# A change to a kernel

A Trainium2 kernel in raw Bass. Each change is traced through the code before it is run; then its result is given, and at the end why.

## The inputs

From the reference program:

~~~python
kernel_name = 'mk_adj_ffn_d1_adj_r2_4bbfe2'
~~~

The reference program's inputs, by name, type and shape:

~~~text
x: float32 [16, 512, 128]
adj: float32 [16, 512, 512]
L0_gnn_gamma: float32 [128]
L0_gnn_beta: float32 [128]
L0_gnn_W_self: float32 [128, 128]
L0_gnn_W_neigh: float32 [128, 128]
L0_ffn_Wg: float32 [128, 8]
L0_ffn_bg: float32 [8]
L0_ffn_bias: float32 [8]
L0_ffn_W1: float32 [8, 128, 256]
L0_ffn_b1: float32 [8, 256]
L0_ffn_W2: float32 [8, 256, 128]
L0_ffn_b2: float32 [8, 128]
~~~

## The kernel

This version passes the check below. Parts that the changes do not touch are left out, as marked.

~~~python
from contextlib import ExitStack
import concourse.bass as bass
from concourse import mybir
F32 = mybir.dt.float32
BF16 = mybir.dt.bfloat16
F16 = mybir.dt.float16
I32 = mybir.dt.int32
ALU = mybir.AluOpType
ACT = mybir.ActivationFunctionType
AX_X = mybir.AxisListType.X
RMAX = bass.bass_isa.ReduceOp.max
P = 128
EPS = 1e-5
def gnn_moe_kernel(nc, x, adj, gamma, beta, w_self, w_neigh, w_gate, b_gate, bias_gate, w1, b1, w2, b2, out):
    B, N, D = x.shape
    E, _, H = w1.shape
    T = N // P
    HC = H // P
    TOKENS = B * N
    PAIRS = [(a, b) for a in range(E) for b in range(a + 1, E)]
    NPAIR = len(PAIRS)
    REGION = TOKENS + P
    DUMMY = NPAIR * REGION
    FULL = TOKENS // P
    TILES = FULL + NPAIR
    ROW = D + 8
    MEAN, RSTD, WA, TOKEN = D, D + 1, D + 2, D + 4
    SKIPPED = 1 << 20
    TURNS = B // 2
    assert N == T * P == 512 and D == P and E == 8 and B % 2 == 0 and HC == 2
    sorted_rows = nc.dram_tensor("sorted_rows", (DUMMY + P, ROW), F32, kind="Internal").ap()
    b1_parts = nc.dram_tensor("b1_parts", (3, E * H), BF16, kind="Internal").ap()
    b2_parts = nc.dram_tensor("b2_parts", (3, E * D), BF16, kind="Internal").ap()
    x_v = x.rearrange("b (t p) d -> b p t d", p=P)
    adj_v = adj.rearrange("b (t p) j -> b p t j", p=P)
    out_rows = out.rearrange("b n d -> (b n) d")
    with ExitStack() as ctx:
        def sb(name, shape, dt=F32):
            return ctx.enter_context(nc.sbuf_tensor(name, shape, dt))
        def pair_of(name, shape, dt=F32):
            return [sb(f"{name}{i}", shape, dt) for i in range(2)]
        def bank(name):
            return ctx.enter_context(nc.psum_tensor(name, [P, 512], F32))
        def sem(name):
            return ctx.enter_context(nc.semaphore(name))
        def sem2(name):
            return [sem(f"{name}{i}") for i in range(2)]
        ident = sb("ident", [P, P])
        ones_bf = sb("ones_bf", [P, P], BF16)
        before = sb("before", [P, P], BF16)
# ... lines 51 to 53 left out
        zero_i = sb("zero_i", [P, 1], I32)
# ... lines 55 to 76 left out
        b_all = sb("b_all", [P, E, H + D], BF16)
# ... lines 78 to 93 left out
        def view(dims):
            lo = used[0]
            used[0] += dims[0] * dims[1]
            assert used[0] <= TILES * ROW
            return shared[:, lo:used[0]].rearrange("p (a b) -> p a b", a=dims[0])
# ... lines 99 to 137 left out
        slot = pair_of("slot", [P, T], I32)
# ... lines 139 to 152 left out
        ones_pair = sb("ones_pair", [P, NPAIR])
        rest_of = sb("rest_of", [P, NPAIR])
        rest_row = sb("rest_row", [P, NPAIR])
        table = sb("table", [1, 3, P], I32)
        pad_row = sb("pad_row", [1, NPAIR], I32)
        token = pair_of("token", [P, 1], I32)
        w_two = pair_of("w_two", [P, 2, 4, H], F16)
        b_two = pair_of("b_two", [P, 2, H + D], BF16)
        tn = pair_of("tn", [P, D])
        th = pair_of("th", [P, P], F16)
        tl = pair_of("tl", [P, P], F16)
        hh = pair_of("hh", [P, 2 * HC * P], F16)
        hl = pair_of("hl", [P, 2 * HC * P], F16)
        ya = pair_of("ya", [P, D])
        yb = pair_of("yb", [P, D])
        yo = pair_of("yo", [P, D])
        bank_a = [bank("bank_a0"), bank("bank_a1")]
        bank_x = bank("bank_x")
        bank_z = bank("bank_z")
# ... lines 172 to 180 left out
        scattered = sem2("scattered")
        bias_out, bias_placed = sem("bias_out"), sem("bias_placed")
        pads_out = sem("pads_out")
        tile_loaded = [sem(f"tile_loaded{i}") for i in range(2)]
        stored = sem2("stored")
        pool_c, dve_c, act_c, peak_ready = sem("pool_c"), sem("dve_c"), sem("act_c"), sem("peak_ready")
        var_ready, y_ready = sem("var_ready"), sem("y_ready")
        u_ready, ug_ready, xn_ready = sem("u_ready"), sem("ug_ready"), sem("xn_ready")
# ... lines 189 to 202 left out
        count_made, tab_steps, tab_ready, tab_t, tab_row = (
            sem("count_made"), sem("tab_steps"), sem("tab_ready"), sem("tab_t"), sem("tab_row"))
        w_placed, b_placed = sem("w_placed"), sem("b_placed")
        tn_ready, t_made, th_ready, tl_ready = sem("tn_ready"), sem("t_made"), sem("th_ready"), sem("tl_ready")
        h_made, hh_ready, hl_ready = sem("h_made"), sem("hh_ready"), sem("hl_ready")
        y_made, ya_ready, yb_ready, yo_ready = sem("y_made"), sem("ya_ready"), sem("yb_ready"), sem("yo_ready")
        class graph:
            def __init__(self, n, turn, par):
                self.n, self.turn, self.par = n, turn, par
        def pipeline(eng, count, stages, step, between=None):
            def at(i):
                return graph(i, i // 2, i % 2) if 0 <= i < count else None
            peeled = 2 * ((stages + 2) // 2)
            for i in range(peeled):
                step(*[at(i - j) for j in range(stages)])
                if between:
                    between(i)
            with eng.Fori(peeled // 2, count // 2) as turn:
                for par in range(2):
                    step(*[graph(turn * 2 + (par - j), turn + (par - j) // 2, (par - j) % 2)
                           for j in range(stages)])
            for i in range(count, count + stages - 1):
                step(*[at(i - j) for j in range(stages)])
        def after(eng, signal, value):
            if not isinstance(value, int) or value > 0:
                eng.wait_ge(signal, value)
        def apart(eng, met, signal, value):
            if not isinstance(value, int):
                value = eng.to_reg(value)
            eng.wait_ge(*met)
            eng.wait_ge(signal, value)
        class Steps:
            def __init__(self, eng, own, n, per):
                self.eng, self.own, self.base, self.per, self.n = eng, own, n * per, per, 0
            def then(self, ins, met=None):
                self.n += 1
                assert self.n <= self.per
                ins.then_inc(self.own, 1)
                if met:
                    apart(self.eng, met, self.own, self.base + self.n)
                else:
                    self.eng.wait_ge(self.own, self.base + self.n)
            def close(self):
                assert self.n == self.per, (self.n, self.per)
        def each(ap, n):
            return ap.unsqueeze(2).broadcast_to([P, T, n])
        def per_tile(ap, n):
            return ap.unsqueeze(1).broadcast_to([P, T, n])
        LOADS = 11
        POOL_BLANK, POOL_ALL = 6, 19
        DVE_GATE, DVE_PEAK, DVE_BIAS, DVE_ALL = 2, 4, 4 + 12, 4 + 12 + 2
        ACT_W = 2
        block = ctx.enter_context(nc.Block())
        @block.sync
        def _(sp_e):
            def load_graph(g):
                after(sp_e, adj_t_made, T * (g.n - 1))
                after(sp_e, deg_ready, g.n - 1)
                sp_e.dma_start(adj_s[g.par][:], adj_v[g.n]).then_inc(adj_in[g.par], 16)
                after(sp_e, u_ready, g.n - 1)
                sp_e.dma_start(x_s[g.par][:], x_v[g.n]).then_inc(x_in[g.par], 16)
                after(sp_e, x1_ready, g.n - 1)
                sp_e.dma_start(xr_s[g.par][:], x_v[g.n]).then_inc(xr_in[g.par], 16)
            def load_rest(i):
                if i == 0:
                    for dst, src in ((gamma_b[:], gamma.partition_broadcast(P)), (beta_b[:], beta.partition_broadcast(P)),
                                     (w_self_s[:], w_self), (w_neigh_s[:], w_neigh), (w_gate_s[:], w_gate),
                                     (gate_row[:, 0, :], b_gate.unsqueeze(0)),
                                     (gate_row[:, 1, :], bias_gate.unsqueeze(0))):
                        sp_e.dma_start(dst, src).then_inc(consts_in, 16)
                if i == 1:
                    b1_v = b1.rearrange("e h -> (e h)").rearrange("(p c) -> p c", p=P)
                    b2_v = b2.rearrange("e d -> (e d)").rearrange("(p c) -> p c", p=P)
                    for dst, src in ((w1f[:], w1.rearrange("e d h -> d e h")),
                                     (w2f[:], w2.rearrange("e (c h) d -> h e c d", h=P)),
                                     (bv[:, 0:NB1], b1_v), (bv[:, NB1:NB1 + NB2], b2_v)):
                        sp_e.dma_start(dst, src).then_inc(weights_in, 16)
                    sp_e.wait_ge(pool_c, POOL_BLANK)
                    sp_e.dma_start(sorted_rows[DUMMY:DUMMY + P, :], blank_rows[:]).then_inc(pads_out, 16)
            pipeline(sp_e, B, 1, load_graph, load_rest)
            sp_e.wait_ge(pool_c, POOL_ALL)
            sp_e.wait_ge(dve_c, DVE_BIAS)
            sp_e.dma_start(b1_parts.rearrange("s (p c) -> p s c", p=P), bpart[:, :, 0:NB1]).then_inc(bias_out, 16)
            sp_e.dma_start(b2_parts.rearrange("s (p c) -> p s c", p=P), bpart[:, :, NB1:NB1 + NB2]).then_inc(bias_out, 16)
            sp_e.wait_ge(bias_out, 16 * 2)
            sp_e.dma_start(b_all[0:3, :, 0:H], b1_parts.rearrange("s (e h) -> s e h", e=E)).then_inc(bias_placed, 16)
            sp_e.dma_start(b_all[0:3, :, H:H + D], b2_parts.rearrange("s (e h) -> s e h", e=E)).then_inc(bias_placed, 16)
            sp_e.wait_ge(tab_ready, 2)
            for par in range(2):
                sp_e.wait_ge(scattered[par], 16 * T * TURNS)
            sp_e.wait_ge(pads_out, 16)
            def load_tile(g):
                row = sp_e.value_load(table[0:1, 0, bass.ds(g.n, 1)], min_val=0, max_val=DUMMY)
                after(sp_e, tile_loaded[g.par], 16 * g.turn)
                sp_e.wait_ge(tab_ready, 2)
                sp_e.dma_start(rows_in[:, bass.ds(g.n, 1), :].rearrange("p a d -> p (a d)"),
                               sorted_rows[bass.ds(row, P), :]).then_inc(tile_loaded[g.par], 16)
            def pad(q):
                row = sp_e.value_load(pad_row[0:1, bass.ds(q, 1)], min_val=0, max_val=DUMMY)
                sp_e.dma_start(sorted_rows[bass.ds(row, P), :], blank_rows[:]).then_inc(pads_out, 16)
            for par in range(2):
                load_tile(graph(par, 0, par))
            with sp_e.Fori(1, FULL // 2) as turn:
                for par in range(2):
                    load_tile(graph(turn * 2 + par, turn, par))
            with sp_e.Fori(0, NPAIR) as q:
                pad(q)
            sp_e.wait_ge(pads_out, 16 * (NPAIR + 1))
            with sp_e.Fori(FULL // 2, TILES // 2) as turn:
                for par in range(2):
                    load_tile(graph(turn * 2 + par, turn, par))
            for par in range(2):
                sp_e.wait_ge(stored[par], 16 * (TILES // 2))
        @block.gpsimd
        def _(pool):
            count = [0]
            def made(ins, wait=False):
                count[0] += 1
                ins.then_inc(pool_c, 1)
                if wait:
                    pool.wait_ge(pool_c, count[0])
            made(pool.memset(ident[:], 0.0), True)
            made(pool.affine_select(out=ident[:], in_=ident[:], compare_op=ALU.not_equal, fill=1.0, base=0,
# ... lines 326 to 365 left out
            def affine(g):
                pool.wait_ge(u_ready, g.n + 1)
                after(pool, xn_t_made, g.n - 1)
                after(pool, sxn_ready, g.n - 1)
                pool.tensor_tensor(xn_s[g.par][:], u_s[g.par][:], per_tile(gamma_b[:], D),
                                   ALU.mult).then_inc(ug_ready, 1)
                pool.wait_ge(ug_ready, g.n + 1)
                pool.tensor_tensor(xn_s[g.par][:], xn_s[g.par][:], per_tile(beta_b[:], D),
                                   ALU.add).then_inc(xn_ready, 1)
# ... lines 375 to 403 left out
            def graphs(g1, g2, g3):
                if g1:
                    affine(g1)
                if g2:
                    residual(g2)
                if g3:
                    weights(g3)
                    scatter(g3)
            def between(i):
                constants(i)
                if i == 1:
                    pool.wait_ge(dve_c, DVE_PEAK)
                    pool.partition_all_reduce(peak_all[:], peak2[:], P, RMAX).then_inc(peak_ready, 1)
            pool.wait_ge(consts_in, 16 * 7)
            pipeline(pool, B, 3, graphs, between)
            def finish(g):
                pool.wait_ge(yb_ready, g.n + 1)
                after(pool, stored[g.par], 16 * g.turn)
                pool.wait_ge(pool_c, POOL_ALL)
                row = rows_in[:, bass.ds(g.n, 1), :].rearrange("p a d -> p (a d)")
                pool.tensor_tensor(yo[g.par][:], yb[g.par][:], row[:, 0:D], ALU.add)
                pool.tensor_tensor(token[g.par][:], row[:, TOKEN:TOKEN + 1].bitcast(I32), zero_i[:],
                                   ALU.add).then_inc(yo_ready, 1)
                apart(pool, (pool_c, POOL_ALL), yo_ready, g.n + 1)
                pool.indirect_dma_start(
                    out_rows, bass.IndirectOffsetOnAxis(ap=token[g.par][:], axis=0),
                    yo[g.par][:], None, bounds_check=TOKENS - 1, oob_is_err=False).then_inc(stored[g.par], 16)
            pipeline(pool, TILES, 4, lambda g1, g2, g3, g4: g4 and finish(g4))
        @block.scalar
        def _(act):
            act.preload_act_table_set("natural_log_exp_and_others")
            def root(dst, src, n):
                act.activation(dst[1], src, ACT.Ln).then_inc(n[0], 1)
                act.wait_ge(n[0], n[1])
                return act.activation(dst[0], dst[1], ACT.Exp, scale=-0.5)
            def first_guess(g):
                act.wait_ge(var_ready, g.n + 1)
                r = rs[g.par]
                root((r[:, 1, :], r[:, 2, :]), r[:, 0, :], (act1, g.n + 1)).then_inc(y_ready, 1)
            def sum_rows(g):
                act.wait_ge(adj_in[g.par], 16 * (g.turn + 1))
                after(act, sxn_ready, g.n - 1)
                for t in range(T):
                    last = act.activation(junk[:, t, :], adj_s[g.par][:, t, :], ACT.Copy,
                                          accum_out=deg[g.par][:, 0, t:t + 1])
                last.then_inc(deg_ready, 1)
            def evacuate(g, t):
                act.wait_ge(adj_t_made, T * g.n + t + 1)
                if t == 0:
                    after(act, z_made, g.n - 1)
                act.activation(adj_t[g.par][:, t, :], bank_a[t % 2][:], ACT.Copy,
                               accum_out=deg[g.par][:, 1, t:t + 1]).then_inc(adj_t_ready, 1)
            def degree_guess(g):
                act.wait_ge(degc_ready, g.n + 1)
                d = deg_w[g.par]
                root((d[:, 0], d[:, 1]), deg_c[g.par][:], (act2, g.n + 1)).then_inc(degy_ready, 1)
            def xn_out(g):
                act.wait_ge(xn_t_made, g.n + 1)
                after(act, p_made, g.n - 1)
                act.activation(xn_t[g.par][:], bank_x[:], ACT.Copy).then_inc(xn_t_ready, 1)
            def p_out(g):
                act.wait_ge(p_made, g.n + 1)
                after(act, pre_ready, g.n - 1)
                act.activation(p_s[g.par][:], bank_p[:], ACT.Copy).then_inc(p_ready, 1)
            def softplus(g):
                act.wait_ge(pre_ready, g.n + 1)
                after(act, x1_ready, g.n - 1)
                act.activation(pre_c[g.par][:], pre_c[g.par][:], ACT.Exp).then_inc(act3, 1)
                act.wait_ge(act3, g.n + 1)
                act.activation(sp[g.par][:].rearrange("p t d -> p (t d)"), pre_c[g.par][:], ACT.Ln, bias=1.0).then_inc(lg_ready, 1)
            def second_guess(g):
                act.wait_ge(var2_ready, g.n + 1)
                r = rs2[g.par]
                root((r[:, 1, :], r[:, 2, :]), r[:, 0, :], (act4, g.n + 1)).then_inc(y2_ready, 1)
            def x2_out(g):
                act.wait_ge(x2_t_made, g.n + 1)
                act.activation(x2_t[g.par][:], bank_x[:], ACT.Copy).then_inc(x2_t_ready, 1)
            def gate_exp(g):
                act.wait_ge(gap_ready, g.n + 1)
                after(act, scattered[g.par], 16 * T * g.turn)
                act.activation(e4[g.par][:], m4[g.par][:, 4, :], ACT.Exp).then_inc(e_ready, 1)
            def graphs(g1, g2, g3):
# ... lines 486 to 503 left out
                if g2:
                    softplus(g2)
                    second_guess(g2)
            def between(i):
                if i == 2:
                    act.wait_ge(weights_in, 16 * 4)
                    act.wait_ge(dve_c, DVE_BIAS)
                    act.activation(w_all[:, :, 0, :], w1f[:], ACT.Copy,
                                   scale=scale_f[:, 0:1]).then_inc(act_c, 1)
                    act.activation(w_all[:, :, 2, :], w2f[:].rearrange("p e c d -> p e (c d)"), ACT.Copy,
                                   scale=scale_f[:, 1:2]).then_inc(act_c, 1)
            pipeline(act, B, 3, graphs, between)
            def place_biases(g):
                two = [act.value_load(table[0:1, c, bass.ds(g.n, 1)], min_val=0, max_val=E - 1) for c in (1, 2)]
                after(act, y_made, g.n - 1)
                for k, e in enumerate(two):
                    ins = act.activation(b_two[g.par][:, k], b_all[:, bass.ds(e, 1), :].rearrange("p e h -> p (e h)"), ACT.Copy)
                ins.then_inc(b_placed, 1)
            def lead_x(g):
                act.wait_ge(t_made, g.n + 1)
                act.activation(th[g.par][:], bank_t[g.par][:, 0:P], ACT.Copy).then_inc(th_ready, 1)
            def lead_h(g):
                act.wait_ge(h_made, g.n + 1)
                after(act, y_made, g.n - 1)
                act.activation(hh[g.par][:], bank_h[g.par][:], ACT.Relu).then_inc(hh_ready, 1)
            def first_expert(g):
                act.wait_ge(y_made, g.n + 1)
                after(act, yb_ready, g.n - 1)
                act.wait_ge(dve_c, DVE_ALL)
                row = rows_in[:, bass.ds(g.n, 1), :].rearrange("p a d -> p (a d)")
                act.activation(ya[g.par][:], bank_y[g.par][:, 0:D], ACT.Copy,
                               scale=row[:, WA:WA + 1]).then_inc(ya_ready, 1)
            def tiles(g1, g2, g3, g4):
                if g2:
                    lead_x(g2)
                if g4:
                    first_expert(g4)
                if g2:
                    place_biases(g2)
                if g3:
                    lead_h(g3)
            act.wait_ge(tab_ready, 2)
            act.wait_ge(bias_placed, 16 * 2)
            pipeline(act, TILES, 4, tiles)
        @block.vector
        def _(dve):
            count = [0]
            def made(ins, wait=True):
                count[0] += 1
                ins.then_inc(dve_c, 1)
                if wait:
                    dve.wait_ge(dve_c, count[0])
            def newton(s, r, arg, y, t1, t2, dst):
                s.then(dve.scalar_tensor_tensor(out=t1, in0=y, scalar=-0.5, in1=arg, op0=ALU.mult, op1=ALU.mult))
                s.then(dve.tensor_tensor(t2, t1, y, ALU.mult))
                s.then(dve.scalar_tensor_tensor(out=dst, in0=t2, scalar=1.5, in1=y, op0=ALU.add, op1=ALU.mult))
# ... lines 560 to 582 left out
            def degrees(g):
                dve.wait_ge(deg_ready, g.n + 1)
                dve.wait_ge(adj_t_ready, T * (g.n + 1))
                dve.tensor_scalar(deg_c[g.par][:], deg[g.par][:], 1e-18, None, ALU.max).then_inc(degc_ready, 1)
# ... lines 587 to 600 left out
            def z_out(g):
                dve.wait_ge(z_made, g.n + 1)
                after(dve, g_made, g.n - 1)
                dve.tensor_copy(z_t[g.par][:, 0, :], bank_z[:]).then_inc(z_ready, 1)
# ... lines 605 to 617 left out
            def soft(g):
                dve.wait_ge(lg_ready, g.n + 1)
                soft_s = sp[g.par][:].rearrange("p t d -> p (t d)")
                dve.tensor_tensor(soft_s, soft_s, pre[g.par][:], ALU.max).then_inc(sp_ready, 1)
# ... lines 622 to 671 left out
            def place(g):
                i = g.par
                dve.wait_ge(rank_made, g.n + 1)
                s = Steps(dve, dve8, g.n, 2)
                s.then(dve.tensor_tensor(picked[i][:], rank_p, pick[i][:], ALU.mult))
                s.then(dve.tensor_reduce(slot_f[i][:], picked[i][:], AX_X, ALU.add))
                s.close()
                dve.tensor_copy(slot[i][:], slot_f[i][:]).then_inc(slot_ready, 1)
# ... lines 680 to 700 left out
            def between(i):
                if i == 0:
                    dve.wait_ge(weights_in, 16 * 4)
                    dve.tensor_reduce(peak[:, 1:2], bv[:, 0:NB1], AX_X, ALU.max, apply_absolute_value=True)
                    dve.tensor_reduce(peak2[:, 1:2], w2f[:].rearrange("p e c d -> p (e c d)"), AX_X, ALU.max,
                                      apply_absolute_value=True)
                    made(dve.tensor_reduce(peak[:, 0:1], w1f[:].rearrange("p e h -> p (e h)"), AX_X, ALU.max,
                                           apply_absolute_value=True))
                    made(dve.tensor_tensor(peak2[:, 0:1], peak[:, 0:1], peak[:, 1:2], ALU.max))
                    assert count[0] == DVE_PEAK
                if i == 1:
                    dve.wait_ge(peak_ready, 1)
                    made(dve.tensor_scalar(peak_c[:], peak_all[:], 1e-30, None, ALU.max))
                    made(dve.tensor_scalar(expo[:], peak_c[:].bitcast(I32), 0x7F800000, None, ALU.bitwise_and))
                    made(dve.tensor_scalar(scale_f[:].bitcast(I32), expo[:], -1.0, float(261 << 23), ALU.mult, ALU.add))
                    made(dve.tensor_scalar(inv_f[:].bitcast(I32), expo[:], float(7 << 23), None, ALU.subtract))
                    made(dve.tensor_tensor(scale12[:], scale_f[:, 0:1], scale_f[:, 1:2], ALU.mult))
                    made(dve.tensor_tensor(inv12[:], inv_f[:, 0:1], inv_f[:, 1:2], ALU.mult))
                    dve.tensor_scalar(brest[:, 0, 0:NB1], bv[:, 0:NB1], scale_f[:, 0:1], None, ALU.mult)
                    made(dve.tensor_scalar(brest[:, 0, NB1:NB1 + NB2], bv[:, NB1:NB1 + NB2], scale12[:], None, ALU.mult))
                    made(dve.tensor_copy(bpart[:, 0, :], brest[:, 0, :]))
                    made(dve.tensor_tensor(brest[:, 1, :], brest[:, 0, :], bpart[:, 0, :], ALU.subtract))
                    made(dve.tensor_copy(bpart[:, 1, :], brest[:, 1, :]))
                    made(dve.tensor_tensor(brest[:, 0, :], brest[:, 1, :], bpart[:, 1, :], ALU.subtract))
                    made(dve.tensor_copy(bpart[:, 2, :], brest[:, 0, :]))
                    assert count[0] == DVE_BIAS, count
                if i == 3:
                    dve.wait_ge(act_c, 2)
                    made(dve.scalar_tensor_tensor(out=w_all[:, :, 1, :], in0=w1f[:],
                                                  scalar=scale_f[:, 0:1], in1=w_all[:, :, 0, :], op0=ALU.mult, op1=ALU.subtract), False)
                    made(dve.scalar_tensor_tensor(out=w_all[:, :, 3, :], in0=w2f[:].rearrange("p e c d -> p e (c d)"),
                                                  scalar=scale_f[:, 1:2], in1=w_all[:, :, 2, :],
                                                  op0=ALU.mult, op1=ALU.subtract), False)
                    assert count[0] == DVE_ALL
            dve.wait_ge(consts_in, 16 * 7)
            made(dve.tensor_tensor(w_sum[:], w_self_s[:], w_neigh_s[:], ALU.add))
            made(dve.tensor_tensor(gate_bias[:], gate_row[:, 0, :].unsqueeze(1).broadcast_to([1, T, E]),
                                   gate_row[:, 1, :].unsqueeze(1).broadcast_to([1, T, E]), ALU.add))
            assert count[0] == DVE_GATE
            pipeline(dve, B, 3, graphs, between)
            tab = [0]
            def step(ins):
                tab[0] += 1
                ins.then_inc(tab_steps, 1)
                dve.wait_ge(tab_steps, tab[0])
            dve.wait_ge(count_made, 1)
# ... lines 747 to 775 left out
            step(dve.tensor_tensor(vals[:, 1:2], tile_row[:, 3:4], vals[:, 1:2], ALU.add))
            dve.tensor_copy(tab_cols[:], vals[:, 1:4]).then_inc(tab_ready, 1)
            dve.wait_ge(tab_t, 1)
            dve.tensor_copy(table[:].rearrange("p c n -> p (c n)"), bank_z[0:1, 0:3 * P]).then_inc(tab_ready, 1)
            def normal_row(g):
                dve.wait_ge(tile_loaded[g.par], 16 * (g.turn + 1))
                after(dve, t_made, g.n - 1)
                row = rows_in[:, bass.ds(g.n, 1), :].rearrange("p a d -> p (a d)")
                dve.tensor_scalar(tn[g.par][:], row[:, 0:D], row[:, MEAN:MEAN + 1], row[:, RSTD:RSTD + 1],
                                  ALU.subtract, ALU.mult).then_inc(tn_ready, 1)
            def experts(eng, g):
                return [eng.value_load(table[0:1, c, bass.ds(g.n, 1)], min_val=0, max_val=E - 1) for c in (1, 2)]
            def place_weights(g):
                two = experts(dve, g)
                after(dve, y_made, g.n - 1)
                for k, e in enumerate(two):
                    ins = dve.tensor_copy(w_two[g.par][:, k].rearrange("p i h -> p (i h)"),
                                          w_all[:, bass.ds(e, 1), :, :].rearrange("p e i h -> p (e i h)"))
                ins.then_inc(w_placed, 1)
            def rest_x(g):
                dve.wait_ge(th_ready, g.n + 1)
                dve.tensor_tensor(tl[g.par][:], bank_t[g.par][:, 0:P], th[g.par][:], ALU.subtract).then_inc(tl_ready, 1)
            def rest_h(g):
                dve.wait_ge(hh_ready, g.n + 1)
                dve.scalar_tensor_tensor(out=hl[g.par][:], in0=bank_h[g.par][:], scalar=0.0, in1=hh[g.par][:],
                                         op0=ALU.max, op1=ALU.subtract).then_inc(hl_ready, 1)
            def both_experts(g):
                dve.wait_ge(ya_ready, g.n + 1)
                after(dve, yo_ready, g.n - 1)
                row = rows_in[:, bass.ds(g.n, 1), :].rearrange("p a d -> p (a d)")
                dve.scalar_tensor_tensor(out=yb[g.par][:], in0=bank_y[g.par][:, D:2 * D], scalar=row[:, WA + 1:WA + 2],
                                         in1=ya[g.par][:], op0=ALU.mult, op1=ALU.add).then_inc(yb_ready, 1)
            def tiles(g1, g2, g3, g4):
                if g1:
                    normal_row(g1)
                if g2:
                    rest_x(g2)
                if g4:
                    both_experts(g4)
                if g2:
                    place_weights(g2)
                if g3:
                    rest_h(g3)
            dve.wait_ge(tab_ready, 2)
            pipeline(dve, TILES, 4, tiles)
        @block.tensor
        def _(pe):
            pe.wait_ge(pool_c, POOL_BLANK)
            pe.wait_ge(dve_c, DVE_GATE)
            def turn_adj(g, t):
                if t == 0:
                    pe.wait_ge(adj_in[g.par], 16 * (g.turn + 1))
                after(pe, adj_t_ready, T * g.n + t - 1)
                for r in range(T):
                    last = pe.transpose(bank_a[t % 2][:, r * P:(r + 1) * P], adj_s[g.par][:, r, t * P:(t + 1) * P], ident[:])
                last.then_inc(adj_t_made, 1)
            def turn_xn(g):
                pe.wait_ge(xn_ready, g.n + 1)
                after(pe, x2_t_ready, g.n - 1)
                for t in range(T):
                    last = pe.transpose(bank_x[:, t * P:(t + 1) * P], xn_s[g.par][:, t, :], ident[:])
                last.then_inc(xn_t_made, 1)
            def product(g, t):
                if t == 0:
                    pe.wait_ge(sxn_ready, g.n + 1)
                    pe.wait_ge(adj_t_ready, T * (g.n + 1))
                    after(pe, z_ready, g.n)
                mm = pe.matmul(bank_z[:], sxn[g.par][:, t, :], adj_t[g.par][:, t, :], start=(t == 0), stop=(t == T - 1))
                if t == T - 1:
                    mm.then_inc(z_made, 1)
            def own_part(g):
                pe.wait_ge(xn_t_ready, g.n + 1)
                after(pe, p_ready, g.n)
                for t in range(T):
                    mm = pe.matmul(bank_p[:, t * D:(t + 1) * D], xn_t[g.par][:, t * P:(t + 1) * P], w_sum[:],
                                   start=True, stop=True)
                mm.then_inc(p_made, 1)
            def neighbour_part(g):
                pe.wait_ge(z_ready, g.n + 1)
                after(pe, pre_ready, g.n)
                for t in range(T):
                    mm = pe.matmul(bank_g[:, t * D:(t + 1) * D], z_t[g.par][:, 0, t * P:(t + 1) * P], w_neigh_s[:],
                                   start=True, stop=True)
                mm.then_inc(g_made, 1)
            def turn_x2(g):
                pe.wait_ge(x2_ready, g.n + 1)
                pe.wait_ge(xn_t_ready, min(g.n + 2, B) if isinstance(g.n, int) else g.n + 2)
                for t in range(T):
                    last = pe.transpose(bank_x[:, t * P:(t + 1) * P], x2[g.par][:, t, :], ident[:])
                last.then_inc(x2_t_made, 1)
# ... lines 866 to 874 left out
            def pair_cols(lo, hi):
                return bank_r[:, lo * NPAIR:hi * NPAIR]
# ... lines 877 to 896 left out
            def graphs(g1, g2, g3, g4):
# ... lines 898 to 923 left out
                if g1:
                    turn_xn(g1)
            def between(i):
                if i == 0:
                    pe.wait_ge(pool_c, POOL_ALL)
                    pe.matmul(rank_p, p_row[:], pair_base[:].rearrange("p t q -> p (t q)"), start=True, stop=False,
                              skip_group_check=True)
            pipeline(pe, B, 4, graphs, between)
            pe.matmul(pair_cols(0, 1), zero_bf[:], pick[0][:, 0, :], start=False, stop=True,
                      skip_group_check=True).then_inc(count_made, 1)
            pe.wait_ge(tab_ready, 1)
            for c in range(3):
                mm = pe.matmul(bank_z[0:1, c * P:(c + 1) * P], tab_cols[:, c:c + 1], ident[:], start=True, stop=True)
            mm.then_inc(tab_t, 1)
            pe.wait_ge(tab_ready, 2)
            def turn_rows(g):
                pe.wait_ge(tn_ready, g.n + 1)
                after(pe, tl_ready, g.n - 1)
                pe.transpose(bank_t[g.par][:, 0:P], tn[g.par][:], ident[:]).then_inc(t_made, 1)
            def first_layer(g):
                pe.wait_ge(tl_ready, g.n + 1)
                pe.wait_ge(w_placed, g.n + 1)
                pe.wait_ge(b_placed, g.n + 1)
                after(pe, hl_ready, g.n - 1)
                for k in range(2):
                    for c in range(HC):
                        o = bank_h[g.par][:, (k * HC + c) * P:(k * HC + c + 1) * P]
                        lead, rest = (w_two[g.par][:, k, i, c * P:(c + 1) * P] for i in (0, 1))
                        pe.matmul(o, b_two[g.par][:, k, c * P:(c + 1) * P], ones_bf[:], start=True, stop=False)
                        pe.matmul(o, rest, th[g.par][:], start=False, stop=False)
                        pe.matmul(o, lead, tl[g.par][:], start=False, stop=False)
                        mm = pe.matmul(o, lead, th[g.par][:], start=False, stop=True)
                mm.then_inc(h_made, 1)
            def second_layer(g):
                pe.wait_ge(hl_ready, g.n + 1)
                after(pe, yb_ready, g.n - 1)
                for k in range(2):
                    o = bank_y[g.par][:, k * D:(k + 1) * D]
                    pe.matmul(o, ones_bf[:], b_two[g.par][:, k, H:H + D], start=True, stop=False)
                    for c in range(HC):
                        w_lead, w_rest = (w_two[g.par][:, k, i, c * D:(c + 1) * D] for i in (2, 3))
                        lead, rest = (v[g.par][:, (k * HC + c) * P:(k * HC + c + 1) * P] for v in (hh, hl))
                        pe.matmul(o, rest, w_lead, start=False, stop=False)
                        pe.matmul(o, lead, w_rest, start=False, stop=False)
                        mm = pe.matmul(o, lead, w_lead, start=False, stop=(c == HC - 1))
                mm.then_inc(y_made, 1)
            def tiles(g1, g2, g3, g4):
                if g2:
                    turn_rows(g2)
                if g4:
                    second_layer(g4)
                if g3:
                    first_layer(g3)
            pipeline(pe, TILES, 4, tiles)
_INS = ["x", "adj", "L0_gnn_gamma", "L0_gnn_beta", "L0_gnn_W_self", "L0_gnn_W_neigh", "L0_ffn_Wg", "L0_ffn_bg",
        "L0_ffn_bias", "L0_ffn_W1", "L0_ffn_b1", "L0_ffn_W2", "L0_ffn_b2"]
def kernel(**inputs):
    import numpy as _np
    import concourse.bacc as _bacc
    from concourse import mybir as _mybir
    from concourse.bass_utils import run_bass_kernel_spmd as _run
    nc = _bacc.Bacc("TRN2", target_bir_lowering=False, num_devices=1)
    arrays, args = {}, []
    for name in _INS:
        a = _np.ascontiguousarray(inputs[name])
        arrays[f"in_{name}_dram"] = a
        args.append(nc.dram_tensor(f"in_{name}_dram", a.shape, _mybir.dt.from_np(a.dtype), kind="ExternalInput").ap())
    shape = inputs["x"].shape
    args.append(nc.dram_tensor("out_dram", shape, _mybir.dt.float32, kind="ExternalOutput").ap())
    gnn_moe_kernel(nc, *args)
    r = _run(nc, [arrays], core_ids=[0])
    return r.results[0]["out_dram"]
~~~

## The check

Each version is built for the chip and then run in the instruction-level simulator with its race detector on. The run must end, and the outputs must be finite and agree with the reference within bounds. A version can fail by a data race, a semaphore race, a deadlock, NaN or inf, wrong values, a read of memory that it has not written, or a refusal by the build. The simulator fills memory that was never written with NaN and refuses most reads of bytes that still belong to an earlier tile. The race detector takes semaphore waits and drains, with what follows from them, as order. Queue order serves between TensorE's matmuls and transposes, except in the row-tile case below; on another engine it does not order a compute instruction's write after an earlier compute instruction's read, whatever the distance. It also counts as data races, when nothing orders them, two engines on one PSUM bank and 32-partition quadrant, reads included; two matmuls from different row tiles of one tiling mode into one bank and quadrant; and two Pool instructions in which different Q7 cores both read or both write the same 16 partitions, the cores being counted from each operand's start partition. A wait on an engine's compute instruction covers its earlier compute instructions. Most reads of SBUF or PSUM bytes last written under another tensor's name are refused, padding included.

## Change 1, to the kernel above

~~~diff
--- before.py
+++ after.py
@@ -153,11 +153,11 @@
         ones_pair = sb("ones_pair", [P, NPAIR])
         rest_of = sb("rest_of", [P, NPAIR])
         rest_row = sb("rest_row", [P, NPAIR])
-        table = sb("table", [1, 3, P], I32)
+        table = sb("table", [1, P, 3], I32)
         pad_row = sb("pad_row", [1, NPAIR], I32)
-        token = pair_of("token", [P, 1], I32)
-        w_two = pair_of("w_two", [P, 2, 4, H], F16)
-        b_two = pair_of("b_two", [P, 2, H + D], BF16)
+        token = [sb(f"token{i}", [P, 1], I32) for i in range(4)]
+        w_two = [sb(f"w_two{i}", [P, 2, 4, H], F16) for i in range(4)]
+        b_two = [sb(f"b_two{i}", [P, 2, H + D], BF16) for i in range(4)]
         tn = pair_of("tn", [P, D])
         th = pair_of("th", [P, P], F16)
         tl = pair_of("tl", [P, P], F16)
@@ -165,7 +165,7 @@
         hl = pair_of("hl", [P, 2 * HC * P], F16)
         ya = pair_of("ya", [P, D])
         yb = pair_of("yb", [P, D])
-        yo = pair_of("yo", [P, D])
+        yo = [sb(f"yo{i}", [P, D]) for i in range(4)]
         bank_a = [bank("bank_a0"), bank("bank_a1")]
         bank_x = bank("bank_x")
         bank_z = bank("bank_z")
@@ -181,8 +181,8 @@
         scattered = sem2("scattered")
         bias_out, bias_placed = sem("bias_out"), sem("bias_placed")
         pads_out = sem("pads_out")
-        tile_loaded = [sem(f"tile_loaded{i}") for i in range(2)]
-        stored = sem2("stored")
+        tile_loaded = [sem(f"tile_loaded{i}") for i in range(4)]
+        stored = [sem(f"stored{i}") for i in range(4)]
         pool_c, dve_c, act_c, peak_ready = sem("pool_c"), sem("dve_c"), sem("act_c"), sem("peak_ready")
         var_ready, y_ready = sem("var_ready"), sem("y_ready")
         u_ready, ug_ready, xn_ready = sem("u_ready"), sem("ug_ready"), sem("xn_ready")
@@ -206,22 +206,30 @@
         tn_ready, t_made, th_ready, tl_ready = sem("tn_ready"), sem("t_made"), sem("th_ready"), sem("tl_ready")
         h_made, hh_ready, hl_ready = sem("h_made"), sem("hh_ready"), sem("hl_ready")
         y_made, ya_ready, yb_ready, yo_ready = sem("y_made"), sem("ya_ready"), sem("yb_ready"), sem("yo_ready")
-        class graph:
-            def __init__(self, n, turn, par):
-                self.n, self.turn, self.par = n, turn, par
-        def pipeline(eng, count, stages, step, between=None):
+        class Item:
+            def __init__(self, n, par, turn, slot):
+                self.n, self.par, self.turn, self.slot = n, par, turn, slot
+        def item(n, unroll=2):
+            return Item(n, n % 2, n // unroll, n % unroll)
+        def pipeline(eng, count, stages, step, unroll=2, between=None, begin=None):
             def at(i):
-                return graph(i, i // 2, i % 2) if 0 <= i < count else None
-            peeled = 2 * ((stages + 2) // 2)
+                return item(i, unroll) if 0 <= i < count else None
+            peeled = -(-(stages - 1 + unroll) // unroll) * unroll
             for i in range(peeled):
+                if begin and i % unroll == 0:
+                    begin(i)
                 step(*[at(i - j) for j in range(stages)])
                 if between:
                     between(i)
-            with eng.Fori(peeled // 2, count // 2) as turn:
-                for par in range(2):
-                    step(*[graph(turn * 2 + (par - j), turn + (par - j) // 2, (par - j) % 2)
+            with eng.Fori(peeled // unroll, count // unroll) as turn:
+                if begin:
+                    begin(turn * unroll)
+                for i in range(unroll):
+                    step(*[Item(turn * unroll + (i - j), (i - j) % 2, turn + (i - j) // unroll, (i - j) % unroll)
                            for j in range(stages)])
             for i in range(count, count + stages - 1):
+                if begin and i % unroll == 0:
+                    begin(i)
                 step(*[at(i - j) for j in range(stages)])
         def after(eng, signal, value):
             if not isinstance(value, int) or value > 0:
@@ -248,10 +256,20 @@
             return ap.unsqueeze(2).broadcast_to([P, T, n])
         def per_tile(ap, n):
             return ap.unsqueeze(1).broadcast_to([P, T, n])
-        LOADS = 11
+        U = 4
         POOL_BLANK, POOL_ALL = 6, 19
         DVE_GATE, DVE_PEAK, DVE_BIAS, DVE_ALL = 2, 4, 4 + 12, 4 + 12 + 2
         ACT_W = 2
+        PLACE = 2
+        def expert_numbers(eng, i):
+            first, count = i - PLACE, U
+            if isinstance(i, int):
+                first, count = max(first, 0), min(i - PLACE + U, TILES) - max(first, 0)
+            _, numbers = nc.values_load_multi_w_load_instructions(
+                table[0:1, bass.ds(first, count), 1:3], engines=[eng.engine], min_val=0, max_val=E - 1,
+                skip_runtime_bounds_check_because="the table was made with numbers of experts alone")
+            slot = first % U if isinstance(i, int) else -PLACE % U
+            return {(slot + k) % U: numbers[2 * k:2 * k + 2] for k in range(count)}
         block = ctx.enter_context(nc.Block())
         @block.sync
         def _(sp_e):
@@ -279,7 +297,7 @@
                         sp_e.dma_start(dst, src).then_inc(weights_in, 16)
                     sp_e.wait_ge(pool_c, POOL_BLANK)
                     sp_e.dma_start(sorted_rows[DUMMY:DUMMY + P, :], blank_rows[:]).then_inc(pads_out, 16)
-            pipeline(sp_e, B, 1, load_graph, load_rest)
+            pipeline(sp_e, B, 1, load_graph, between=load_rest)
             sp_e.wait_ge(pool_c, POOL_ALL)
             sp_e.wait_ge(dve_c, DVE_BIAS)
             sp_e.dma_start(b1_parts.rearrange("s (p c) -> p s c", p=P), bpart[:, :, 0:NB1]).then_inc(bias_out, 16)
@@ -292,27 +310,27 @@
                 sp_e.wait_ge(scattered[par], 16 * T * TURNS)
             sp_e.wait_ge(pads_out, 16)
             def load_tile(g):
-                row = sp_e.value_load(table[0:1, 0, bass.ds(g.n, 1)], min_val=0, max_val=DUMMY)
-                after(sp_e, tile_loaded[g.par], 16 * g.turn)
+                row = sp_e.value_load(table[0:1, bass.ds(g.n, 1), 0], min_val=0, max_val=DUMMY)
+                after(sp_e, tile_loaded[g.slot], 16 * g.turn)
                 sp_e.wait_ge(tab_ready, 2)
                 sp_e.dma_start(rows_in[:, bass.ds(g.n, 1), :].rearrange("p a d -> p (a d)"),
-                               sorted_rows[bass.ds(row, P), :]).then_inc(tile_loaded[g.par], 16)
+                               sorted_rows[bass.ds(row, P), :]).then_inc(tile_loaded[g.slot], 16)
             def pad(q):
                 row = sp_e.value_load(pad_row[0:1, bass.ds(q, 1)], min_val=0, max_val=DUMMY)
                 sp_e.dma_start(sorted_rows[bass.ds(row, P), :], blank_rows[:]).then_inc(pads_out, 16)
-            for par in range(2):
-                load_tile(graph(par, 0, par))
-            with sp_e.Fori(1, FULL // 2) as turn:
-                for par in range(2):
-                    load_tile(graph(turn * 2 + par, turn, par))
+            for i in range(U):
+                load_tile(item(i, U))
+            with sp_e.Fori(1, FULL // U) as turn:
+                for i in range(U):
+                    load_tile(Item(turn * U + i, i % 2, turn, i))
             with sp_e.Fori(0, NPAIR) as q:
                 pad(q)
             sp_e.wait_ge(pads_out, 16 * (NPAIR + 1))
-            with sp_e.Fori(FULL // 2, TILES // 2) as turn:
-                for par in range(2):
-                    load_tile(graph(turn * 2 + par, turn, par))
-            for par in range(2):
-                sp_e.wait_ge(stored[par], 16 * (TILES // 2))
+            with sp_e.Fori(FULL // U, TILES // U) as turn:
+                for i in range(U):
+                    load_tile(Item(turn * U + i, i % 2, turn, i))
+            for i in range(U):
+                sp_e.wait_ge(stored[i], 16 * (TILES // U))
         @block.gpsimd
         def _(pool):
             count = [0]
@@ -415,20 +433,20 @@
                     pool.wait_ge(dve_c, DVE_PEAK)
                     pool.partition_all_reduce(peak_all[:], peak2[:], P, RMAX).then_inc(peak_ready, 1)
             pool.wait_ge(consts_in, 16 * 7)
-            pipeline(pool, B, 3, graphs, between)
+            pipeline(pool, B, 3, graphs, between=between)
             def finish(g):
                 pool.wait_ge(yb_ready, g.n + 1)
-                after(pool, stored[g.par], 16 * g.turn)
+                after(pool, stored[g.slot], 16 * g.turn)
                 pool.wait_ge(pool_c, POOL_ALL)
                 row = rows_in[:, bass.ds(g.n, 1), :].rearrange("p a d -> p (a d)")
-                pool.tensor_tensor(yo[g.par][:], yb[g.par][:], row[:, 0:D], ALU.add)
-                pool.tensor_tensor(token[g.par][:], row[:, TOKEN:TOKEN + 1].bitcast(I32), zero_i[:],
+                pool.tensor_tensor(yo[g.slot][:], yb[g.par][:], row[:, 0:D], ALU.add)
+                pool.tensor_tensor(token[g.slot][:], row[:, TOKEN:TOKEN + 1].bitcast(I32), zero_i[:],
                                    ALU.add).then_inc(yo_ready, 1)
                 apart(pool, (pool_c, POOL_ALL), yo_ready, g.n + 1)
                 pool.indirect_dma_start(
-                    out_rows, bass.IndirectOffsetOnAxis(ap=token[g.par][:], axis=0),
-                    yo[g.par][:], None, bounds_check=TOKENS - 1, oob_is_err=False).then_inc(stored[g.par], 16)
-            pipeline(pool, TILES, 4, lambda g1, g2, g3, g4: g4 and finish(g4))
+                    out_rows, bass.IndirectOffsetOnAxis(ap=token[g.slot][:], axis=0),
+                    yo[g.slot][:], None, bounds_check=TOKENS - 1, oob_is_err=False).then_inc(stored[g.slot], 16)
+            pipeline(pool, TILES, 1, finish, unroll=U)
         @block.scalar
         def _(act):
             act.preload_act_table_set("natural_log_exp_and_others")
@@ -512,12 +530,14 @@
                                    scale=scale_f[:, 0:1]).then_inc(act_c, 1)
                     act.activation(w_all[:, :, 2, :], w2f[:].rearrange("p e c d -> p e (c d)"), ACT.Copy,
                                    scale=scale_f[:, 1:2]).then_inc(act_c, 1)
-            pipeline(act, B, 3, graphs, between)
+            pipeline(act, B, 3, graphs, between=between)
+            experts = {}
+            def load_experts(n):
+                experts.update(expert_numbers(act, n))
             def place_biases(g):
-                two = [act.value_load(table[0:1, c, bass.ds(g.n, 1)], min_val=0, max_val=E - 1) for c in (1, 2)]
-                after(act, y_made, g.n - 1)
-                for k, e in enumerate(two):
-                    ins = act.activation(b_two[g.par][:, k], b_all[:, bass.ds(e, 1), :].rearrange("p e h -> p (e h)"), ACT.Copy)
+                after(act, y_made, g.n - (U - 1))
+                for k, e in enumerate(experts[g.slot]):
+                    ins = act.activation(b_two[g.slot][:, k], b_all[:, bass.ds(e, 1), :].rearrange("p e h -> p (e h)"), ACT.Copy)
                 ins.then_inc(b_placed, 1)
             def lead_x(g):
                 act.wait_ge(t_made, g.n + 1)
@@ -533,18 +553,18 @@
                 row = rows_in[:, bass.ds(g.n, 1), :].rearrange("p a d -> p (a d)")
                 act.activation(ya[g.par][:], bank_y[g.par][:, 0:D], ACT.Copy,
                                scale=row[:, WA:WA + 1]).then_inc(ya_ready, 1)
-            def tiles(g1, g2, g3, g4):
+            def tiles(g0, g1, g2, g3, g4, g5, g6):
+                if g4:
+                    lead_h(g4)
                 if g2:
                     lead_x(g2)
-                if g4:
-                    first_expert(g4)
                 if g2:
                     place_biases(g2)
-                if g3:
-                    lead_h(g3)
+                if g6:
+                    first_expert(g6)
             act.wait_ge(tab_ready, 2)
             act.wait_ge(bias_placed, 16 * 2)
-            pipeline(act, TILES, 4, tiles)
+            pipeline(act, TILES, 7, tiles, unroll=U, begin=load_experts)
         @block.vector
         def _(dve):
             count = [0]
@@ -737,7 +757,7 @@
             made(dve.tensor_tensor(gate_bias[:], gate_row[:, 0, :].unsqueeze(1).broadcast_to([1, T, E]),
                                    gate_row[:, 1, :].unsqueeze(1).broadcast_to([1, T, E]), ALU.add))
             assert count[0] == DVE_GATE
-            pipeline(dve, B, 3, graphs, between)
+            pipeline(dve, B, 3, graphs, between=between)
             tab = [0]
             def step(ins):
                 tab[0] += 1
@@ -776,20 +796,20 @@
             step(dve.tensor_tensor(vals[:, 1:2], tile_row[:, 3:4], vals[:, 1:2], ALU.add))
             dve.tensor_copy(tab_cols[:], vals[:, 1:4]).then_inc(tab_ready, 1)
             dve.wait_ge(tab_t, 1)
-            dve.tensor_copy(table[:].rearrange("p c n -> p (c n)"), bank_z[0:1, 0:3 * P]).then_inc(tab_ready, 1)
+            dve.tensor_copy(table[:].rearrange("p n c -> p c n"), bank_z[0:1, 0:3 * P].rearrange("p (c n) -> p c n", c=3)).then_inc(tab_ready, 1)
             def normal_row(g):
-                dve.wait_ge(tile_loaded[g.par], 16 * (g.turn + 1))
+                dve.wait_ge(tile_loaded[g.slot], 16 * (g.turn + 1))
                 after(dve, t_made, g.n - 1)
                 row = rows_in[:, bass.ds(g.n, 1), :].rearrange("p a d -> p (a d)")
                 dve.tensor_scalar(tn[g.par][:], row[:, 0:D], row[:, MEAN:MEAN + 1], row[:, RSTD:RSTD + 1],
                                   ALU.subtract, ALU.mult).then_inc(tn_ready, 1)
-            def experts(eng, g):
-                return [eng.value_load(table[0:1, c, bass.ds(g.n, 1)], min_val=0, max_val=E - 1) for c in (1, 2)]
+            experts = {}
+            def load_experts(n):
+                experts.update(expert_numbers(dve, n))
             def place_weights(g):
-                two = experts(dve, g)
-                after(dve, y_made, g.n - 1)
-                for k, e in enumerate(two):
-                    ins = dve.tensor_copy(w_two[g.par][:, k].rearrange("p i h -> p (i h)"),
+                after(dve, y_made, g.n - (U - 1))
+                for k, e in enumerate(experts[g.slot]):
+                    ins = dve.tensor_copy(w_two[g.slot][:, k].rearrange("p i h -> p (i h)"),
                                           w_all[:, bass.ds(e, 1), :, :].rearrange("p e i h -> p (e i h)"))
                 ins.then_inc(w_placed, 1)
             def rest_x(g):
@@ -805,19 +825,19 @@
                 row = rows_in[:, bass.ds(g.n, 1), :].rearrange("p a d -> p (a d)")
                 dve.scalar_tensor_tensor(out=yb[g.par][:], in0=bank_y[g.par][:, D:2 * D], scalar=row[:, WA + 1:WA + 2],
                                          in1=ya[g.par][:], op0=ALU.mult, op1=ALU.add).then_inc(yb_ready, 1)
-            def tiles(g1, g2, g3, g4):
-                if g1:
-                    normal_row(g1)
+            def tiles(g0, g1, g2, g3, g4, g5, g6):
+                if g2:
+                    place_weights(g2)
+                if g0:
+                    normal_row(g0)
+                if g4:
+                    rest_h(g4)
                 if g2:
                     rest_x(g2)
-                if g4:
-                    both_experts(g4)
-                if g2:
-                    place_weights(g2)
-                if g3:
-                    rest_h(g3)
+                if g6:
+                    both_experts(g6)
             dve.wait_ge(tab_ready, 2)
-            pipeline(dve, TILES, 4, tiles)
+            pipeline(dve, TILES, 7, tiles, unroll=U, begin=load_experts)
         @block.tensor
         def _(pe):
             pe.wait_ge(pool_c, POOL_BLANK)
@@ -928,7 +948,7 @@
                     pe.wait_ge(pool_c, POOL_ALL)
                     pe.matmul(rank_p, p_row[:], pair_base[:].rearrange("p t q -> p (t q)"), start=True, stop=False,
                               skip_group_check=True)
-            pipeline(pe, B, 4, graphs, between)
+            pipeline(pe, B, 4, graphs, between=between)
             pe.matmul(pair_cols(0, 1), zero_bf[:], pick[0][:, 0, :], start=False, stop=True,
                       skip_group_check=True).then_inc(count_made, 1)
             pe.wait_ge(tab_ready, 1)
@@ -948,8 +968,8 @@
                 for k in range(2):
                     for c in range(HC):
                         o = bank_h[g.par][:, (k * HC + c) * P:(k * HC + c + 1) * P]
-                        lead, rest = (w_two[g.par][:, k, i, c * P:(c + 1) * P] for i in (0, 1))
-                        pe.matmul(o, b_two[g.par][:, k, c * P:(c + 1) * P], ones_bf[:], start=True, stop=False)
+                        lead, rest = (w_two[g.slot][:, k, i, c * P:(c + 1) * P] for i in (0, 1))
+                        pe.matmul(o, b_two[g.slot][:, k, c * P:(c + 1) * P], ones_bf[:], start=True, stop=False)
                         pe.matmul(o, rest, th[g.par][:], start=False, stop=False)
                         pe.matmul(o, lead, tl[g.par][:], start=False, stop=False)
                         mm = pe.matmul(o, lead, th[g.par][:], start=False, stop=True)
@@ -959,22 +979,22 @@
                 after(pe, yb_ready, g.n - 1)
                 for k in range(2):
                     o = bank_y[g.par][:, k * D:(k + 1) * D]
-                    pe.matmul(o, ones_bf[:], b_two[g.par][:, k, H:H + D], start=True, stop=False)
+                    pe.matmul(o, ones_bf[:], b_two[g.slot][:, k, H:H + D], start=True, stop=False)
                     for c in range(HC):
-                        w_lead, w_rest = (w_two[g.par][:, k, i, c * D:(c + 1) * D] for i in (2, 3))
+                        w_lead, w_rest = (w_two[g.slot][:, k, i, c * D:(c + 1) * D] for i in (2, 3))
                         lead, rest = (v[g.par][:, (k * HC + c) * P:(k * HC + c + 1) * P] for v in (hh, hl))
                         pe.matmul(o, rest, w_lead, start=False, stop=False)
                         pe.matmul(o, lead, w_rest, start=False, stop=False)
                         mm = pe.matmul(o, lead, w_lead, start=False, stop=(c == HC - 1))
                 mm.then_inc(y_made, 1)
-            def tiles(g1, g2, g3, g4):
-                if g2:
-                    turn_rows(g2)
-                if g4:
-                    second_layer(g4)
+            def tiles(g0, g1, g2, g3, g4, g5):
+                if g1:
+                    turn_rows(g1)
                 if g3:
                     first_layer(g3)
-            pipeline(pe, TILES, 4, tiles)
+                if g5:
+                    second_layer(g5)
+            pipeline(pe, TILES, 6, tiles, unroll=U)
 _INS = ["x", "adj", "L0_gnn_gamma", "L0_gnn_beta", "L0_gnn_W_self", "L0_gnn_W_neigh", "L0_ffn_Wg", "L0_ffn_bg",
         "L0_ffn_bias", "L0_ffn_W1", "L0_ffn_b1", "L0_ffn_W2", "L0_ffn_b2"]
 def kernel(**inputs):
~~~

### Trace

**1. Hunks, in order.**
- `table` becomes `[1, P, 3]`. `token`, `w_two`, `b_two` and `yo` go from two to four buffers.
- `tile_loaded` and `stored` become four semaphores each.
- `graph` becomes `Item`, with a `slot`. `pipeline` gains `unroll` and `begin`.
- `LOADS` goes; `U = 4`, `PLACE = 2` and `expert_numbers` come.
- SP loads tiles by four slots. Pool's `finish` uses `slot`, with one stage.
- ACT and DVE tile pipelines have 7 stages in a new order, with `begin=load_experts`. PE has 6 stages.
- The copy that fills `table` is transposed through its access pattern.
- The graph pipelines pass `between` by keyword.

**2. Are the graph pipelines unchanged?** Old `peeled = 2 * ((stages + 2) // 2)` gives 2, 4, 6 for 1, 3, 4 stages. The new form with unroll 2 gives ceil(2/2)·2 = 2, ceil(4/2)·2 = 4 and ceil(5/2)·2 = 6. These are equal, and `between=` reaches its parameter. `LOADS` has no printed use; whether an omitted line uses it is not visible.

**3. Tile counts.** N = 512 and E = 8, so FULL = 4B, NPAIR = 28, TILES = 4B + 28. Four divides both FULL and TILES. For 7 stages peeled = ceil(10/4)·4 = 12, for 6 stages ceil(9/4)·4 = 12, and for `finish` 4. Within a loop trip, `(i - j) % unroll` and `turn + (i - j) // unroll` give the right slot and turn, negative differences included.

**4. SP and its semaphores.** Slots 0..3 are loaded at turn 0; the loops run turns 1..B-1, then B..B+6. Before each reuse, `after(sp_e, tile_loaded[g.slot], 16 * g.turn)` waits for the previous DMA on that semaphore. `normal_row` waits for 16·(turn+1), which only the full set of earlier increments can meet. `stored[slot]` is gated by `16 * g.turn` in `finish`, and its final value is 16·(TILES/4). No two DMAs share one of these semaphores in flight.

**5. Is `th` overwritten too early?** PE at iteration i runs `turn_rows(i-1)`, then `first_layer(i-3)`. So `t_made >= n+1` no longer covers `first_layer(n-2)`, which follows in that same iteration. ACT at iteration n+2, however, first runs `lead_h(n-2)`, whose `act.wait_ge(h_made, g.n + 1)` waits for `first_layer(n-2)`. `lead_x(n)` comes after it. The DVE reader `rest_x(n-2)` is covered because `turn_rows(n)` waited on `tl_ready` at n-1. The suspicion closes on the reordering in ACT's `tiles`.

**6. `tl`, `hh`, `hl`.** On DVE, `rest_h(n-2)` precedes `rest_x(n)` and its `hh_ready` wait implies `h_made` for n-2, so `tl` is free. `lead_h(n)` waits on `y_made` at n-1, meaning `second_layer(n-2)`, which itself waited on `hl_ready` for n-2. `hl` follows from `hh_ready`.

**7. The four-buffer tensors.** `place_weights(n)` and `place_biases(n)` wait on `y_made >= n-3`, which means `second_layer(n-4)` is complete; it is the last reader of that slot. For n ≤ 3 nothing has been written before. PE reads `w_two[g.slot]` after `w_placed` and `b_placed` at n+1. For Pool, `yo` and `token` are rewritten after the slot's store, and the indirect DMA follows the wait on `yo_ready`.

**8. PSUM.** `bank_t`: `turn_rows(n)` waits for `rest_x(n-2)`. `bank_h`: `first_layer(n)` waits on `hl_ready` n-1. `bank_y`: `second_layer(n)` waits on `yb_ready` n-1, and ACT's read precedes DVE's through `ya_ready`. The Trainium skill requires different engines to be kept off one bank and quadrant at the same time, and these waits do that. Aliases in the omitted bank lines are not visible.

**9. Deadlock?** Take DVE iteration i. `place_weights(i-2)` needs `second_layer(i-6)`, from PE iteration i-1. `rest_h(i-4)` needs `lead_h(i-4)` in ACT iteration i, hence `first_layer(i-4)` in PE iteration i-1. `rest_x(i-2)` needs `turn_rows(i-2)` in PE iteration i-1. `both_experts(i-6)` needs `second_layer(i-6)` and `finish(i-8)`. PE iteration i needs `tn_ready` for i-1, `tl_ready` for i-3 and `hl_ready` for i-5, all from DVE iteration i-1. There is no cycle.

**10. The table.** The DVE copy writes `[1,3,128]` with steps 1 and 3 from a matching PSUM view; the destination is SBUF, so a strided int32 write is allowed. `table[0, n, c]` gets bank column c·128+n. Every reader waits on `tab_ready` 2. SP reads component 0 and the expert loads read components 1 and 2.

**11. `expert_numbers`, first and middle trips.** `begin(0)`: first = max(-2, 0) = 0, count = min(2, TILES) - 0 = 2, slots 0 and 1. They are used at i = 2 and 3 for tiles 0 and 1. `begin(4)`: first 2, count 4, slots 2, 3, 0, 1, used for tiles 2..5. In the loop, first = 4·turn - 2, count 4, and slot starts at `-PLACE % U` = 2. All are right, and `numbers[2 * k:2 * k + 2]` matches the table's order.

**12. `expert_numbers`, the tail.** The tail runs i from TILES to TILES + 5, and `begin` fires where i % 4 == 0. At i = TILES: first = TILES - 2, count = min(TILES + 2, TILES) - (TILES - 2) = 2, which is right. At i = TILES + 4 it fires again: first = TILES + 2, and `min(i - PLACE + U, TILES) - max(first, 0)` = TILES - (TILES + 2) = -2.

**13. Is that call skipped anywhere?** `if begin and i % unroll == 0: begin(i)` does not test for remaining placements, and `load_experts` passes n straight on. The expression `table[0:1, bass.ds(first, count), 1:3]` is evaluated before any range test, with start TILES + 2 and size -2. Only the dict comprehension would treat `range(-2)` harmlessly. ACT and DVE both reach it, since both have six tail iterations. The operand has a negative extent on a statically known slice, so no register load can be formed from it. An access pattern needs a positive count. A builder that let it through would emit no load, and no later `g2` uses the numbers, so the values would then stay right.

**14. Space.** Growth per partition is 8192 bytes for `w_two`, 3072 for `b_two`, 1024 for `yo`, plus tokens. The total cannot be formed, as many allocations are omitted.

**15. Weighing.** The buffer reuse, bank order and semaphore counts all close. One place does not: the extra `begin(TILES + 4)` on ACT and DVE asks for a slice of size -2. It is met on every build, before anything runs, and is expected to be refused there. The remaining doubt is whether the slice builder tolerates an empty extent, in which case the kernel should pass.

Verdict before the run: the build refuses it (chance of passing: 36 in 100).

### Result

The version passed the check.

## Why change 1 passed

A near version deadlocked:

~~~text
DeadlockException: Deadlock detected!
simulate(): machine quiescent with 5 timeline(s) still parked — deadlock:
  Core 0: DVE waits for PE, PE waits for DVE.
  The program has branches, so an instruction said to be still to come may never run.
  Core 0: DVE is stuck at I-4911 (FusedRegOps, just before kernel.py:809): y_made (Sem191) is 0 and must be >= 1. PE I-4215 (Matmult, kernel.py:984) would add 1, but comes 33 instructions after I-4179, where PE is stuck; 15 more instructions would add to it.
[cut]
~~~

From that version to this one (the hunks that bear on the fault; 2 others are left out):

~~~diff
--- before.py
+++ after.py
@@ -261,11 +261,14 @@
         DVE_GATE, DVE_PEAK, DVE_BIAS, DVE_ALL = 2, 4, 4 + 12, 4 + 12 + 2
         ACT_W = 2
-        def expert_numbers(eng, n):
-            if isinstance(n, int) and n >= TILES:
-                return [None] * U
+        PLACE = 2
+        def expert_numbers(eng, i):
+            first, count = i - PLACE, U
+            if isinstance(i, int):
+                first, count = max(first, 0), min(i - PLACE + U, TILES) - max(first, 0)
             _, numbers = nc.values_load_multi_w_load_instructions(
-                table[0:1, bass.ds(n, U), 1:3], engines=[eng.engine], min_val=0, max_val=E - 1,
+                table[0:1, bass.ds(first, count), 1:3], engines=[eng.engine], min_val=0, max_val=E - 1,
                 skip_runtime_bounds_check_because="the table was made with numbers of experts alone")
-            return [numbers[2 * i:2 * i + 2] for i in range(U)]
+            slot = first % U if isinstance(i, int) else -PLACE % U
+            return {(slot + k) % U: numbers[2 * k:2 * k + 2] for k in range(count)}
         block = ctx.enter_context(nc.Block())
         @block.sync
@@ -556,6 +559,6 @@
                 if g2:
                     lead_x(g2)
-                if g0:
-                    place_biases(g0)
+                if g2:
+                    place_biases(g2)
                 if g6:
                     first_expert(g6)
@@ -824,6 +827,7 @@
                                          in1=ya[g.par][:], op0=ALU.mult, op1=ALU.add).then_inc(yb_ready, 1)
             def tiles(g0, g1, g2, g3, g4, g5, g6):
+                if g2:
+                    place_weights(g2)
                 if g0:
-                    place_weights(g0)
                     normal_row(g0)
                 if g4:
~~~

The easiest place to break was the new buffer wait, `after(dve, y_made, g.n - (U - 1))`, set against where each tile is placed. By the code's counts, placing tile 4 needs `y_made >= 1`, which is `second_layer(0)` on PE iteration 5. That needs `rest_h(0)` on DVE iteration 4.

The near version called `place_weights(g0)` first in DVE iteration 4, ahead of `normal_row` and `rest_h`. DVE therefore waited for a result that its own later instruction had to enable. The message agrees: DVE is stuck with `y_made` at 0 and needing 1, and PE waits for DVE. Which wait holds PE at I-4179 is not printed; likely it is `turn_rows(4)` on `tn_ready`.

Here `if g2:` with `place_weights(g2)` places tile 4 at iteration 6, after `rest_h(0)` at iteration 4. In general tile n waits on `second_layer(n-4)`, PE iteration n+1, whose `hl` comes from DVE iteration n. PE needs the weights only at iteration n+3. `place_biases(g2)` on ACT follows the same distance, and `PLACE = 2` shifts the expert loads to match.

The `begin(TILES + 4)` call with count -2 does occur, and the build accepted it. Its `range(count)` is empty, so no number from it is used.

On a chip. No chip run of this version is shown, and a pass in the simulator leaves that open.

The trace in hindsight. Step 13 went wrong: "no register load can be formed from it". The arithmetic of step 12 holds, since `begin` does fire at TILES + 4 with count -2. The refusal, however, was assumed: no printed line, message or page states that the builder rejects that slice.

The printed code did show the result to be harmless in values. `for k in range(count)` adds no entry, `experts.update` keeps the old ones, and the last placement is tile TILES - 1 at iteration TILES + 1, served by `begin(TILES)`. Step 13 said this itself, so the verdict rested on unknown builder behaviour. What the builder emits for that call is not printed.

Step 9 reached the right conclusion but left out legs: PE iteration i also waits on `w_placed` and `b_placed` for tile i-3, both from iteration i-1 of DVE and ACT, and `place_biases(i-2)` has the same `y_made` wait. These legs close too. The other counts recheck.

To carry over. When a software pipeline gets deeper, count for each buffer-reuse wait the iteration that produces the awaited value, and check that the waiting engine has already issued everything it depends on. An odd slice whose results are never used should not be forecast as a refusal without a stated rule.
